# A change to a kernel

A Trainium2 kernel in raw Bass. Each change is traced through the code before it is run; then its result is given, and at the end why.

## The inputs

The reference program's inputs, by name, type and shape:

~~~text
x: float32 [12500, 256]
src: int32 [200000]
dst: int32 [200000]
L0_gnn_W_neigh: float32 [256, 256]
L0_gnn_W_self: float32 [256, 256]
L0_gnn_b_self: float32 [256]
L1_gnn_W0: float32 [256, 256]
L1_gnn_al0: float32 [4, 64]
L1_gnn_ar0: float32 [4, 64]
L1_gnn_b0: float32 [256]
L1_gnn_W1: float32 [256, 256]
L1_gnn_al1: float32 [4, 64]
L1_gnn_ar1: float32 [4, 64]
L1_gnn_b1: float32 [256]
~~~

## The kernel

This version passes the check below. Parts that the changes do not touch are left out, as marked.

~~~python
from contextlib import ExitStack
from dataclasses import dataclass
import concourse.bass as bass
from concourse import mybir
F32 = mybir.dt.float32
I32 = mybir.dt.int32
ACT = mybir.ActivationFunctionType
ALU = mybir.AluOpType
AX = mybir.AxisListType
P = 128
NODES, D, EDGES = 12500, 256, 200000
HEADS, HD = 4, 64
NT = -(-NODES // P)
NPAD = NT * P
NTAB = NPAD + 2 * P
LAST_ROWS = NODES - (NT - 1) * P
CT = 16
CE = CT * P
SLOTS = 3
NCH = -(-EDGES // CE)
# ... lines 21 to 25 left out
QUADS, QT = 4, 4
QE = QT * P
ROWS = HEADS * CT
TURN = 1024
AW = HEADS * (HD + 1)
ROW = AW + HEADS
ACC_TILES = NT + 2
GROUP, HALF = 14, 7
NG = NT // GROUP
# ... lines 35 to 39 left out
PAD_NODE = NPAD - 1
REC = 2 * CT + 2 * QUADS
# ... lines 42 to 56 left out
        return self.by(-1)
def gnn_kernel(nc, x, src, dst, w_neigh, w_self, b_self,
               w0, al0, ar0, b0, w1, al1, ar1, b1, out):
    ctx = ExitStack()
    with ctx:
        def sb(name, shape, dt=F32):
            return ctx.enter_context(nc.sbuf_tensor(name, shape, dt))
        def pb(name, shape):
# ... lines 65 to 80 stand in the diff
        h0_tab = dram("h0_tab", (NPAD, D))
        z_tab = dram("z_tab", (NTAB, ROW))
        x1_tab = dram("x1_tab", (NTAB, D))
        hin_tab = dram("hin_tab", (NTAB, D))
        rec_tab = dram("rec_tab", (NCH + 1, P, REC), I32)
        pen_rows = dram("pen_rows", (NCH, HEADS, CT, P + 2))
        chain_tab = dram("chain_tab", (NCH, 2 * CT))
        base_tab = dram("base_tab", (NCH, QUADS), I32)
        turn_tab = dram("turn_tab", (NCH, QUADS), I32)
# ... lines 90 to 97 left out
        base_row = sb("base_row", [1, (NCH + 1) * QUADS], I32)
        rounds_i = sb("rounds_i", [1, 2], I32)
        ident = sb("ident", [P, P])
        lanes = sb("lanes", [P, P])
        lane_col = sb("lane_col", [P, 1])
        tile_mask = sb("tile_mask", [ROWS, CT])
        head_mask = sb("head_mask", [ROWS, HEADS])
        head_rows = sb("head_rows", [HEADS, ROWS])
        first_rows = sb("first_rows", [ROWS, HEADS])
        one_c = sb("one_c", [P, 1])
        eps_c = sb("eps_c", [P, 1])
        w_self_neigh = sb("w_self_neigh", [P, 4, D])
        wsT, wnT = w_self_neigh[:, 0:2, :], w_self_neigh[:, 2:4, :]
# ... lines 111 to 117 left out
        wz = [sb(f"wz{i}", [P, 2, D + 2 * HEADS]) for i in range(2)]
        attn = [sb(f"attn{i}", [P, 2, 2 * HEADS]) for i in range(2)]
        bias = [sb(f"bias{i}", [P, D]) for i in range(3)]
# ... lines 121 to 126 left out
        pen = soft_buf(ROWS, SLOTS * (P + 2)).rearrange("p (s c) -> p s c", s=SLOTS)
# ... lines 128 to 142 left out
        stats = sb("stats", [P, GROUP, 6])
        mvg = sb("mvg", [P, GROUP, 2])
        rstd = sb("rstd", [P, GROUP])
        nbias = sb("nbias", [P, GROUP])
# ... lines 147 to 159 left out
        flat = slots[:, :, :, :].rearrange("p a b c -> p (a b c)")
        H = HALF * D
        in_a = flat[:, 0:2 * H].rearrange("p (s t d) -> p s t d", s=2, t=HALF)
        in_b = flat[:, 2 * H:4 * H].rearrange("p (s t d) -> p s t d", s=2, t=HALF)
        z_out = flat[:, 4 * H:4 * H + 2 * HALF * ROW].rearrange("p (s t d) -> p s t d", s=2, t=HALF)
        hot = onehot[:, :, :, :].rearrange("p a b c -> p (a b c)")
# ... lines 166 to 168 left out
        accf = acc[:, :]
        def loop(eng, start, end):
            return nc.Fori(start, end, engines=bass.OrderedEngineSet([eng.engine]), hint_back_edge=True)
        def acc_cols(tile, lo, n):
            return accf[:, bass.ds(tile * AW + lo, n)]
        pair = [pb(f"pair{i}", [P, 2, 512]) for i in range(2)]
        banks = [pair[i // 2][:, i % 2, :] for i in range(BANKS)]
        ps_x = pb("ps_x", [P, 512])
        ps_w = pb("ps_w", [P, 512])
# ... lines 178 to 184 left out
        pool_turn = sem("pool_turn")
        dve_turn = sem("dve_turn")
        pe_turn = sem("pe_turn")
        sp_turn = sem("sp_turn")
# ... lines 189 to 193 left out
        d_i = edge_buf(CE + 2, I32)
        s_i = edge_buf(CE, I32)
        d_f = edge_buf(CE + 2)
        s_f = edge_buf(CE)
        start_f = edge_buf(CE + 1)
        pen_f = edge_buf(CE + 1)
        ch_f = edge_buf(2 * CT)
        lane_ei = edge_buf(CE, I32)
        over_i = edge_buf(CE, I32)
        b_turn = edge_buf(QUADS, I32)
        turn_f = edge_buf(CE)
        lane_f = edge_buf(CE)
        b_first = edge_buf(QUADS, I32)
        b_last = edge_buf(QUADS, I32)
        span_i = edge_buf(QUADS, I32)
        span_f = edge_buf(QUADS)
# ... lines 210 to 228 stand in the diff
                pool.memset(ident[:, :], 0.0)
                pool.memset(er_nodes[:, :], 0.0)
                pool.memset(base_row[:, NCH * QUADS:], 0)
                pool.memset(one_c[:, :], 1.0)
                pool.memset(eps_c[:, :], LN_EPS)
                pool.memset(zero_c[:, :], 0.0)
                pool.iota(cap_i, [[1, NCH]], base=-1, channel_multiplier=0)
# ... lines 236 to 324 stand in the diff
                                                       w[:, a, b * P:b * P + P], ident[:, :])
                    last.then_inc(s_wt, 1)
                    if kind == "Z":
                        pe.wait_ge(s_wc, n + 1)
                        if to:
                            pe.wait_ge(s_mk, to)
                        for a in range(2):
                            for b in range(2):
# ... lines 333 to 342 stand in the diff
                    ins.then_inc(s_ev, 1)
                    dve.wait_ge(s_ev, step[0])
                V.tensor_copy(s_f, s_i)
                V.tensor_single_scalar(b_first, d_i[:, 1:1 + CE:QE], 7, op=ALU.logical_shift_right)
                V.tensor_single_scalar(b_turn, d_i[:, 1:1 + CE:QE], P - 1, op=ALU.bitwise_and)
                firsts = d_i[:, 1:1 + CE:QE]
                V.tensor_tensor(span_i, d_last, firsts, ALU.subtract)
# ... lines 350 to 355 left out
                V.tensor_scalar(pen_f, start_f, NEG, None, ALU.mult)
                V.tensor_tensor(ch_f[:, 0:CT], d_f[:, P:CE + 1:P], d_f[:, 0:CE:P], ALU.not_equal)
                then(V.tensor_tensor(ch_f[:, CT:2 * CT], d_f[:, 1:CE + 1:P], d_f[:, P + 1:CE + 2:P], ALU.not_equal))
                V.tensor_scalar(ch_f, ch_f, NEG, None, ALU.mult)
                V.tensor_single_scalar(b_last, span_i, 7, op=ALU.logical_shift_right)
                then(V.tensor_single_scalar(over_i, over_i, 7, op=ALU.logical_shift_right))
                V.tensor_copy(span_f, b_last)
# ... lines 363 to 420 stand in the diff
                    to, done = ((rec_stage_i[:, 0:NCH, 0:CT], s_sT), (rec_stage[:, 0:NCH, CT:2 * CT], s_dT))[j % 2]
                    V.tensor_copy(to[:, :, j // 2],
                                  pair[j % 2][:, 0, 0:NCH]).then_inc(done, 1)
# ... lines 424 to 431 stand in the diff
                for w, op in enumerate((ALU.is_le, ALU.is_gt)):
                    V.tensor_scalar(rec_stage[:, 0:NCH, 2 * CT + w:REC:2],
                                    turn_bf.rearrange("p (c q) -> p c q", q=QUADS),
                                    lane_col[:, 0:1], None, op).then_inc(s_side, 1)
                row = [0]
                def then(ins):
# ... lines 438 to 444 stand in the diff
                keep = rows[:, 6 * P:6 * P + 4]
                V.memset(twos, float(PAIRS))
                V.memset(upto[0][:, 0:1], 0.0)
                V.memset(upto[1][:, 0:1], 0.0)
                for m in range(PAIRS):
                    V.memset(slot_row[:, PAIRS * NCH + m:PAIRS * NCH + m + 1], NT + m)
                then(V.tensor_copy(cap, cap_i))
# ... lines 452 to 462 left out
                then(V.tensor_scalar(rounds_i[:, 1:2], left[:, 0:1], 1.0, None, ALU.add))
                for m in range(PAIRS):
                    for i in range(2):
                        to = (ready, last_row[:, m:PAIRS * NCH:PAIRS])[i]
                        then(V.tensor_tensor(room, upto[i][:, 1:], upto[i][:, 0:NCH], ALU.subtract))
                        then(V.tensor_scalar(room, room, float(m), None, ALU.is_gt))
                        then(V.tensor_scalar(to, upto[i][:, 0:NCH], float(-NT), None, ALU.add))
# ... lines 470 to 573 stand in the diff
            def sm(n, count=None):
                s[n] = (stage_sem(f"agg_{n}") if count is None else
                        [stage_sem(f"agg_{n}{i}") for i in range(count)])
            for n in ("onehot", "sums", "added", "wz0", "base"):
                sm(n)
            sm("rec", UNROLL)
            s["rows"] = [sem(f"{name}_rows{i}") for i in range(SLOTS)]
# ... lines 581 to 597 left out
            with nc.Block() as block:
                @block.vector
                def _(dve):
                    if not gat:
                        nc.vector.memset(slots[:, :, :, D:D + 1], 1.0)
                        nc.vector.memset(node_z[:, :, :], 1.0)
                    else:
                        nc.vector.memset(er_x[:, :], 0.0)
                @block.gpsimd
                def _(pool):
                    pool.memset(carry[:, :], NEG)
# ... lines 609 to 627 left out
            def x1_load(sp, tiles):
                for m in range(PAIRS):
                    sp.dma_start(node_in[:, m, :], tile_rows(x1_tab, tiles[m])).then_inc(s["node_xin"], 16)
# ... lines 631 to 748 left out
            with nc.Fori(0, rounds if gat else sage_rounds) as rnd:
# ... lines 750 to 772 left out
                        def load(g, c, peeled, last=False, ahead=True):
                            n = g.n + c
                            k = slot(c)
                            if not peeled:
                                sp.wait_ge(s["added"], 2 * (g.q + QUADS * (c - SLOTS + 1)))
                            if ahead:
                                record_load(n + SLOTS, (c + SLOTS) % UNROLL)
                            if gat:
                                if not peeled:
                                    sp.wait_ge(s["weights"], g.n + c - (SLOTS - 1))
                                sp.dma_start(pen[:, k, :], pen_rows[bass.ds(n, 1), :, :, :]
                                             .rearrange("c h t p -> (c h t) p")).then_inc(s["tables"][k], 16)
                                sp.dma_start(chain_pen[:, k, :], chain_tab[bass.ds(n, 1), :]
                                             .broadcast_to([HEADS, 2 * CT])).then_inc(s["tables"][k], 16)
                            else:
                                self_load(g, c, peeled, last)
# ... lines 789 to 1311 left out
                with nc.Block() as block:
                    @block.vector
                    def _(dve):
# ... lines 1315 to 1322 left out
                        V.tensor_copy(base_row[:, 0:NCH * QUADS], row_f).then_inc(b0_, 1)
                        if not gat:
                            row_n = in_a[0:1, 1, 0:2, :].rearrange("p t d -> p (t d)")
                            V.tensor_scalar(left[:, 0:1], left[:, 0:1], 1.0, None, ALU.subtract).then_inc(b0_, 1)
# ... lines 1327 to 1329 left out
                            for m in range(PAIRS):
                                V.tensor_scalar(row_n[:, m:PAIRS * NCH:PAIRS], last_row[:, m:PAIRS * NCH:PAIRS],
                                                left[:, 1:2], float(NT + m), ALU.mult, ALU.add).then_inc(b0_, 1)
# ... lines 1333 to 1335 left out
                    def _(pool):
                        pool.memset(carry[:, :], NEG)
                        pool.inc_swdge_sem(s["rows"], [16 * CT * u for u in USES], mode="sub")
                clear_stage_sems()
            ends_at = [DONE + m for m in range(PAIRS)]
            s_back = sem(f"{name}_back")
            with nc.Block() as block:
                @block.gpsimd
                def _(pool):
                    pool.iota(lane_i, [[1, P]], base=0, channel_multiplier=0).then_inc(s_back, 1)
                    pool.wait_ge(s_back, 1)
                    pool.tensor_copy(lanes[:, :], lane_i)
                @block.sync
                def _(sp):
                    sp.dma_start(base_row[:, 0:NCH * QUADS], base_tab.rearrange("c q -> (c q)").unsqueeze(0)).then_inc(s_back_d, 16)
                    if not gat:
                        x1_load(sp, ends_at)
                        x1_h_store(sp, 0, ends_at)
                        z_store(sp, 0, ends_at)
                        sp.wait_ge(s["node_xout"], 16 * PAIRS)
                        node_stored(sp, 1)
                    sp.wait_ge(s_back_d, 16 * back_count[0])
                if not gat:
                    @block.vector
                    def _(dve):
                        means(dve, 0, ends_at, True)
                        x1_norm(dve, 0)
                        z_tails(dve, 0, ends_at)
                    @block.tensor
                    def _(pe):
                        mean_transposes(pe, 0, True)
                        mean_products(pe, 0, True)
                        h_transposes(pe, 0)
                        z_products(pe, 0)
                    @block.scalar
                    def _(act):
                        mean_copy(act, 0, True)
                        norm_std(act, 0)
                        norm_relu(act, 0, True)
                        h_copy(act, 0)
                        z_copies(act, 0, True)
            if not gat:
                clear_stage_sems()
        s_back_d = sem("s_back_d")
# ... lines 1380 to 1385 stand in the diff
            s_load = [stage_sem(f"node_load{i}") for i in range(2)]
            s_x1l = [stage_sem(f"node_x1load{i}") for i in range(2)]
            s_hout = [stage_sem(f"node_hout{i}") for i in range(2)]
            s_zout = [stage_sem(f"node_zout{i}") for i in range(2)]
            z_w = None if final else wz[layer]
            ahead = 3
            elu_ahead = ahead - 2 if final else ahead - 1
# ... lines 1393 to 1399 left out
            def lhs_copy(eng, g, j, first):
# ... lines 1401 to 1404 left out
                to, of = lhs[:, j % 2, 0:D], pair[j % 2][:, 0, 0:D]
                (nc.vector.tensor_copy(to, of) if norm else
                 nc.scalar.activation(to, of, ACT.Copy)).then_inc(s["cp"], 1)
            if not norm:
                with nc.Block() as block:
                    @block.vector
                    def _(dve):
                        sums = accf.rearrange("p (t h d) -> p t h d", h=HEADS, d=HD + 1)[:, 0:NT, :, HD]
                        inv = w_inv[:, :].rearrange("p (t h) -> p t h", h=HEADS)
                        nc.vector.tensor_scalar(inv, sums, 1e-30, None, ALU.max).then_inc(s["den"], 1)
                        dve.wait_ge(s["den"], 1)
                        nc.vector.reciprocal(w_inv[:, :], w_inv[:, :])
            with nc.Block() as block:
                @block.sync
                def _(sp):
                    def load(g, half):
                        half_load(sp, x1_tab if norm else hin_tab, in_a, g, half, s_load[half], False)
# ... lines 1422 to 1424 left out
                    def store(g, half, last=False):
# ... lines 1426 to 1431 left out
                        if not final:
                            sp.dma_start(store_rows(hin_tab, g, half), in_b[:, half, :, :]).then_inc(s_hout[half], 16)
                            sp.wait_ge(s["zel"], g * GROUP + half * HALF + HALF)
                            sp.wait_ge(s["z"], g * GROUP + half * HALF + HALF)
                            sp.dma_start(store_rows(z_tab, g, half), z_out[:, half, :, :]).then_inc(s_zout[half], 16)
                        elif not last:
                            sp.dma_start(store_rows(out, g, half), v).then_inc(s_hout[half], 16)
                            load_x1(g + 1, half)
                        elif half == 0:
                            sp.dma_start(store_rows(out, g, half), v).then_inc(s_hout[half], 16)
# ... lines 1442 to 1604 left out
                    def _(pool):
                        with loop(pool, 0, NG) as g:
                            for half in range(2):
                                add_bias(pool, g, half)
# ... lines 1609 to 1642 left out
                    def _(pool):
                        if norm:
                            pool.memset(accf[:, :], 0.0)
                        else:
                            with loop(pool, 0, NG) as g:
                                for half in range(2):
                                    add_bias(pool, g, half)
# ... lines 1650 to 1654 left out
                def _(pool):
                    pool.memset(accf[:, cut:], 0.0)
                @block.vector
                def _(dve):
                    nc.vector.memset(accf[:, 0:cut], 0.0)
# ... lines 1660 to 1664 left out
            def _(dve):
                nc.vector.memset(z_out, 1.0).then_inc(s_ones, 1)
# ... lines 1667 to 1674 left out
def kernel(**inputs):
# ... lines 1676 to 1680 left out
    for name in _INS:
        a = np.ascontiguousarray(inputs[name])
        arrays[f"in_{name}"] = a
        args.append(nc.dram_tensor(f"in_{name}", a.shape, mybir.dt.from_np(a.dtype), kind="ExternalInput").ap())
    args.append(nc.dram_tensor("out", (NODES, D), F32, kind="ExternalOutput").ap())
# ... lines 1686 to 1688 left out
~~~

## The check

Each version is built for the chip and then run in the instruction-level simulator with its race detector on. The run must end, and the outputs must be finite and agree with the reference within bounds. A version can fail by a data race, a semaphore race, a deadlock, NaN or inf, wrong values, a read of memory that it has not written, or a refusal by the build. The simulator fills memory that was never written with NaN and refuses most reads of bytes that still belong to an earlier tile.

## Change 1, to the kernel above

~~~diff
--- before.py
+++ after.py
@@ -65,16 +65,20 @@
             return ctx.enter_context(nc.psum_tensor(name, shape, F32))
         def sem(name):
             return ctx.enter_context(nc.semaphore(name))
-        shared = {}
+        shared, taken = [], {}
         def stage_sem(name):
-            if name not in shared:
-                shared[name] = sem(name)
-            return shared[name]
+            if name not in taken:
+                if len(taken) == len(shared):
+                    shared.append(sem(f"stage{len(taken)}_{name}"))
+                taken[name] = shared[len(taken)]
+            return taken[name]
+        def next_stage():
+            taken.clear()
         def clear_stage_sems():
             with nc.Block() as block:
                 @block.sync
                 def _(sp):
-                    for handle in shared.values():
+                    for handle in shared:
                         sp.sem_clear(handle)
         def dram(name, shape, dt=F32):
             return nc.dram_tensor(name, shape, dt, kind="Internal").ap()
@@ -210,19 +214,61 @@
         span_m = edge_buf(1)
         d_last = edge_buf(QUADS, I32)
         whole, rest = EDGES // CE, EDGES % CE
-        s_pad = sem("s_pad")
-        s_eload = sem("s_eload")
-        s_ev = sem("s_ev")
-        s_estore = sem("s_estore")
-        s_masks = sem("s_masks")
-        s_wload = sem("s_wload")
-        s_wzero = sem("s_wzero")
-        raw = [in_a[:, i, :, :].rearrange("p t d -> p (t d)")[:, 0:2 * D]
-               .rearrange("p (c d) -> p c d", c=2) for i in range(2)]
-        wT = in_b[:, 0, :, :].rearrange("p t d -> p (t d)")[:, 0:2 * D].rearrange("p (c d) -> p c d", c=2)
-        lane_i = in_b[:, 1, 0, 0:P].bitcast(I32)
-        lane_ci = in_b[:, 1, 1, 0:1].bitcast(I32)
-        cap_i = in_b[0:1, 1, 2, 0:NCH].bitcast(I32)
+        s_pad = stage_sem("pad")
+        s_eload = stage_sem("eload")
+        s_ev = stage_sem("ev")
+        s_estore = stage_sem("estore")
+        s_masks = stage_sem("masks")
+        s_wload = stage_sem("wload")
+        s_wzero = stage_sem("wzero")
+        s_ident = stage_sem("ident")
+        s_mk = stage_sem("mk")
+        s_wt = stage_sem("wt")
+        s_wc = stage_sem("wc")
+        s_wv = stage_sem("wv")
+        s_e2 = stage_sem("e2")
+        s_eT = stage_sem("eT")
+        s_sT = stage_sem("sT")
+        s_dT = stage_sem("dT")
+        s_sp = stage_sem("sp")
+        s_src = stage_sem("src")
+        s_side = stage_sem("side")
+        s_row = stage_sem("row")
+        s_pen = stage_sem("pen")
+        s_x = [stage_sem(f"xload{i}") for i in range(4)]
+        s_h0 = [stage_sem(f"h0out{i}") for i in range(4)]
+        s_xz = stage_sem("xz")
+        s_bn = stage_sem("bn")
+        s_agg = stage_sem("agg")
+        s_std = stage_sem("std")
+        s_rs = stage_sem("rs")
+        s_relu = stage_sem("relu")
+        WLOADS = 7 + 4 * HEADS
+        EDGE_STEPS = 6
+        HALVES = 2 * NG
+        ring = flat[:, 0:4 * H].rearrange("p (s t d) -> p s t d", s=4, t=HALF)
+        raw = [hot[:, i * 2 * D:(i + 1) * 2 * D].rearrange("p (c d) -> p c d", c=2) for i in range(2)]
+        wT = hot[:, 4 * D:6 * D].rearrange("p (c d) -> p c d", c=2)
+        lane_i = hot[:, 6 * D:6 * D + P].bitcast(I32)
+        lane_ci = hot[:, 6 * D + P:6 * D + P + 1].bitcast(I32)
+        cap_i = hot[0:1, 6 * D + P + 1:6 * D + P + 1 + NCH].bitcast(I32)
+        turn_b = hot[:, 7 * D:7 * D + NCH * QUADS]
+        turn_bf = hot[:, 7 * D + NCH * QUADS:7 * D + 2 * NCH * QUADS]
+        jobs = [("T", raw[0], wsT), ("T", raw[1], wnT), ("Z", wz[0], 0), ("Z", wz[1], 1)]
+        rec_stage = flat[:, 4 * H:4 * H + (NCH + 1) * REC].rearrange("p (c w) -> p c w", w=REC)
+        rec_stage_i = flat[:, 4 * H:4 * H + (NCH + 1) * REC].bitcast(I32).rearrange("p (c w) -> p c w", w=REC)
+        def half_load(sp, tab, buf, g, half, done, rows_limit):
+            if rows_limit:
+                full = (NT - HALF) * P
+                n = (HALF - 1) * P
+                sp.dma_start(buf[:, half, 0:HALF - 1, :],
+                             tab[full:full + n, :].rearrange("(t p) d -> p t d", p=P)).then_inc(done, 16)
+                sp.dma_start(buf[0:LAST_ROWS, half, HALF - 1, :], tab[full + n:NODES, :]).then_inc(done, 16)
+            else:
+                v = tab[bass.ds((g * 2 + half) * HALF * P, HALF * P), :]
+                sp.dma_start(buf[:, half, :, :], v.rearrange("(t p) d -> p t d", p=P)).then_inc(done, 16)
+        def store_rows(tab, g, half):
+            return tab[bass.ds((g * 2 + half) * HALF * P, HALF * P), :].rearrange("(t p) d -> p t d", p=P)
         with nc.Block() as block:
             @block.gpsimd
             def _(pool):
@@ -236,89 +282,135 @@
                 pool.iota(lane_ci, [[1, 1]], base=0, channel_multiplier=1).then_inc(s_masks, 1)
                 pool.iota(lane_i, [[1, P]], base=0, channel_multiplier=0).then_inc(s_masks, 1)
                 pool.wait_ge(s_masks, 2)
-                pool.tensor_copy(lane_col[:, :], lane_ci)
+                pool.tensor_copy(lane_col[:, :], lane_ci).then_inc(s_ident, 1)
                 pool.affine_select(out=ident[:, :], in_=ident[:, :], compare_op=ALU.not_equal, fill=1.0,
-                                   base=0, pattern=[[-1, P]], channel_multiplier=1)
-                pool.tensor_copy(lanes[:, :], lane_i)
-            @block.vector
-            def _(dve):
-                nc.vector.memset(attn[0][:, :, :], 0.0).then_inc(s_wzero, 1)
-                nc.vector.memset(attn[1][:, :, :], 0.0).then_inc(s_wzero, 1)
-                nc.vector.memset(d_i, PAD_NODE).then_inc(s_pad, 1)
-                nc.vector.memset(d_last, PAD_NODE).then_inc(s_pad, 1)
-                nc.vector.memset(s_i, 0).then_inc(s_pad, 1)
-                dve.wait_ge(s_pad, 1)
-                nc.vector.memset(d_i[0:1, 0:1], -1).then_inc(s_pad, 1)
+                                   base=0, pattern=[[-1, P]], channel_multiplier=1).then_inc(s_ident, 1)
+                pool.tensor_copy(lanes[:, :], lane_i).then_inc(s_ident, 1)
+                pool.wait_ge(s_ev, EDGE_STEPS + 2)
+                pool.wait_ge(s_eT, 2 * CT + 1)
+                pool.wait_ge(s_estore, 48)
+                pool.wait_ge(s_pen, 16 * 3 * HEADS + 16)
+                pool.memset(accf, 0.0).then_inc(s_xz, 1)
             @block.sync
             def _(sp):
-                n = 0
-                for w, to in ((w_self, raw[0]), (w_neigh, raw[1]),
-                              (w0, wz[0][:, :, 0:D]), (w1, wz[1][:, :, 0:D])):
-                    sp.dma_start(to, w.rearrange("(c p) d -> p c d", p=P)).then_inc(s_wload, 16)
-                    n += 16
-                for i, b in enumerate((b_self, b0, b1)):
-                    sp.dma_start(bias[i][:, :], b.unsqueeze(0).broadcast_to([P, D])).then_inc(s_wload, 16)
-                    n += 16
-                sp.wait_ge(s_wzero, 2)
-                with nc.allow_non_contiguous_dma(reason="columns of the attention vectors, once"):
-                    for i, pairs in enumerate(((al0, ar0), (al1, ar1))):
-                        for j, a in enumerate(pairs):
-                            for h in range(HEADS):
-                                lo = (h % 2) * HD
-                                c = j * HEADS + h
-                                sp.dma_start(attn[i][lo:lo + HD, h // 2, c:c + 1],
-                                             a[h, :].unsqueeze(1)).then_inc(s_wload, 16)
-                                n += 16
-                sp.wait_ge(s_pad, 4)
-                rows = bass.AP(tensor=dst.tensor, offset=CE - 1, ap=[[CE, whole - 1], [1, CE + 2]])
-                sp.dma_start(d_i[1:whole, :], rows).then_inc(s_eload, 16)
-                sp.dma_start(d_i[0:1, 1:CE + 2], dst[0:CE + 1].unsqueeze(0)).then_inc(s_eload, 16)
-                sp.dma_start(d_i[whole:whole + 1, 0:rest + 1],
-                             dst[whole * CE - 1:EDGES].unsqueeze(0)).then_inc(s_eload, 16)
-                sp.dma_start(s_i[0:whole, :], src[0:whole * CE].rearrange("(c e) -> c e", e=CE)).then_inc(s_eload, 16)
-                sp.dma_start(s_i[whole:whole + 1, 0:rest], src[whole * CE:EDGES].unsqueeze(0)).then_inc(s_eload, 16)
-                with nc.allow_non_contiguous_dma(reason="an edge per quad, once"):
-                    sp.dma_start(d_last[0:whole, :], bass.AP(tensor=dst.tensor, offset=QE - 1,
-                                                             ap=[[CE, whole], [QE, QUADS]])).then_inc(s_eload, 16)
-                    sp.dma_start(d_last[whole:whole + 1, 0:rest // QE],
-                                 bass.AP(tensor=dst.tensor, offset=whole * CE + QE - 1,
-                                         ap=[[CE, 1], [QE, rest // QE]])).then_inc(s_eload, 16)
-                sp.dma_start(d_last[whole:whole + 1, rest // QE:rest // QE + 1],
-                             dst[EDGES - 1:EDGES].unsqueeze(0)).then_inc(s_eload, 16)
-                sp.wait_ge(s_eload, 128)
-                sp.wait_ge(s_wload, n)
-        s_mk = sem("s_mk")
-        s_wt = sem("s_wt")
-        s_wc = sem("s_wc")
-        s_wv = sem("s_wv")
-        jobs = [("T", raw[0], wsT), ("T", raw[1], wnT), ("Z", wz[0], 0), ("Z", wz[1], 1)]
-        with nc.Block() as block:
-            @block.vector
-            def _(dve):
-                sq = ident[0:ROWS, 0:ROWS]
-                nc.vector.tensor_reduce(out=tile_mask[:, :], in_=sq.rearrange("p (h t) -> p t h", h=HEADS),
-                                        axis=AX.X, op=ALU.add)
-                nc.vector.tensor_reduce(out=head_mask[:, :], in_=sq.rearrange("p (h t) -> p h t", h=HEADS),
-                                        axis=AX.X, op=ALU.add)
-                nc.vector.tensor_copy(head_rows[:, :].rearrange("p (h t) -> p h t", h=HEADS),
-                                      ident[0:HEADS, 0:HEADS].unsqueeze(2).broadcast_to([HEADS, HEADS, CT]))
-                nc.vector.tensor_copy(first_rows[:, :],
-                                      sq.rearrange("p (h t) -> p h t", h=HEADS)[:, :, 0])
-                for n, (kind, _, to) in enumerate(jobs):
-                    dve.wait_ge(s_wt, n + 1)
-                    if n >= 3:
-                        dve.wait_ge(s_wv, n - 2)
-                    view = (to if kind == "T" else wT)[:, :, :]
-                    nc.vector.tensor_copy(view.rearrange("p c d -> p (c d)"), ps_x[:, :]).then_inc(s_wc, 1)
-                    if kind == "Z":
-                        dve.wait_ge(s_wv, to + 1)
-                        nc.vector.tensor_copy(wz[to][:, :, D:D + 2 * HEADS],
-                                              ps_w[:, 0:16].rearrange("p (c a) -> p c a", c=2)).then_inc(s_mk, 1)
+                def half_of(tab, i):
+                    return tab[i * HALF * P:(i + 1) * HALF * P, :].rearrange("(t p) d -> p t d", p=P)
+                def x_load(i):
+                    to, done = ring[:, i % 4, :, :], s_x[i % 4]
+                    if i < HALVES - 1:
+                        sp.dma_start(to, half_of(x, i)).then_inc(done, 16)
+                    else:
+                        n = (HALF - 1) * P
+                        sp.dma_start(to[:, 0:HALF - 1, :], x[i * HALF * P:i * HALF * P + n, :]
+                                     .rearrange("(t p) d -> p t d", p=P)).then_inc(done, 16)
+                        sp.dma_start(to[0:LAST_ROWS, HALF - 1, :], x[i * HALF * P + n:NODES, :]).then_inc(done, 16)
+                def edge_loads():
+                    sp.wait_ge(s_pad, 4)
+                    rows = bass.AP(tensor=dst.tensor, offset=CE - 1, ap=[[CE, whole - 1], [1, CE + 2]])
+                    sp.dma_start(d_i[1:whole, :], rows).then_inc(s_eload, 16)
+                    sp.dma_start(d_i[0:1, 1:CE + 2], dst[0:CE + 1].unsqueeze(0)).then_inc(s_eload, 16)
+                    sp.dma_start(d_i[whole:whole + 1, 0:rest + 1],
+                                 dst[whole * CE - 1:EDGES].unsqueeze(0)).then_inc(s_eload, 16)
+                    sp.dma_start(s_i[0:whole, :], src[0:whole * CE].rearrange("(c e) -> c e", e=CE)).then_inc(s_eload, 16)
+                    sp.dma_start(s_i[whole:whole + 1, 0:rest], src[whole * CE:EDGES].unsqueeze(0)).then_inc(s_eload, 16)
+                    with nc.allow_non_contiguous_dma(reason="an edge per quad, once"):
+                        sp.dma_start(d_last[0:whole, :], bass.AP(tensor=dst.tensor, offset=QE - 1,
+                                                                 ap=[[CE, whole], [QE, QUADS]])).then_inc(s_eload, 16)
+                        sp.dma_start(d_last[whole:whole + 1, 0:rest // QE],
+                                     bass.AP(tensor=dst.tensor, offset=whole * CE + QE - 1,
+                                             ap=[[CE, 1], [QE, rest // QE]])).then_inc(s_eload, 16)
+                    sp.dma_start(d_last[whole:whole + 1, rest // QE:rest // QE + 1],
+                                 dst[EDGES - 1:EDGES].unsqueeze(0)).then_inc(s_eload, 16)
+                def weight_loads():
+                    for w, to in ((w_self, raw[0]), (w_neigh, raw[1]),
+                                  (w0, wz[0][:, :, 0:D]), (w1, wz[1][:, :, 0:D])):
+                        sp.dma_start(to, w.rearrange("(c p) d -> p c d", p=P)).then_inc(s_wload, 16)
+                    for i, b in enumerate((b_self, b0, b1)):
+                        sp.dma_start(bias[i][:, :], b.unsqueeze(0).broadcast_to([P, D])).then_inc(s_wload, 16)
+                    sp.wait_ge(s_wzero, 2)
+                    with nc.allow_non_contiguous_dma(reason="columns of the attention vectors, once"):
+                        for i, pairs in enumerate(((al0, ar0), (al1, ar1))):
+                            for j, a in enumerate(pairs):
+                                for h in range(HEADS):
+                                    lo = (h % 2) * HD
+                                    c = j * HEADS + h
+                                    sp.dma_start(attn[i][lo:lo + HD, h // 2, c:c + 1],
+                                                 a[h, :].unsqueeze(1)).then_inc(s_wload, 16)
+                def frame_stores():
+                    sp.wait_ge(s_ev, EDGE_STEPS + 2)
+                    sp.dma_start(base_tab, b_first).then_inc(s_estore, 16)
+                    sp.dma_start(turn_tab, b_turn).then_inc(s_estore, 16)
+                    sp.dma_start(chain_tab, ch_f).then_inc(s_estore, 16)
+                def frame_loads():
+                    sp.wait_ge(s_estore, 48)
+                    sp.dma_start(base_row[:, 0:NCH * QUADS],
+                                 base_tab.rearrange("c q -> (c q)").unsqueeze(0)).then_inc(s_e2, 16)
+                    sp.dma_start(turn_b.bitcast(I32), turn_tab.rearrange("c q -> (c q)").unsqueeze(0)
+                                 .broadcast_to([P, NCH * QUADS])).then_inc(s_e2, 16)
+                def pen_stores():
+                    pv = pen_f[:, 0:CE].rearrange("c (t p) -> c t p", p=P)
+                    for h in range(HEADS):
+                        sp.dma_start(pen_rows[:, h, :, 0:P], pv).then_inc(s_pen, 16)
+                        with nc.allow_non_contiguous_dma(reason="a column per tile, once"):
+                            for col in (P, P + 1):
+                                sp.dma_start(pen_rows[:, h, :, col:col + 1],
+                                             pen_f[:, P:CE + 1:P].unsqueeze(2)).then_inc(s_pen, 16)
+                def record_store():
+                    sp.wait_ge(s_sT, CT + 1)
+                    sp.wait_ge(s_dT, CT)
+                    sp.wait_ge(s_side, 2)
+                    sp.dma_start(rec_tab.rearrange("c p w -> p c w"), rec_stage_i).then_inc(s_src, 16)
+                for i in range(4):
+                    x_load(i)
+                edge_loads()
+                weight_loads()
+                between = {1: frame_stores, 2: frame_loads, 4: pen_stores, 8: record_store}
+                for i in range(HALVES):
+                    sp.wait_ge(s_relu, HALF * i + HALF)
+                    sp.dma_start(half_of(h0_tab, i), ring[:, i % 4, :, :]).then_inc(s_h0[i % 4], 16)
+                    if 1 <= i and i + 3 < HALVES:
+                        sp.wait_ge(s_h0[(i - 1) % 4], 16 * ((i - 1) // 4) + 16)
+                        x_load(i + 3)
+                    if i in between:
+                        between[i]()
+                sp.wait_ge(s_xz, 1)
+                for tab in (x1_tab, hin_tab):
+                    sp.dma_start(tab[NPAD:NTAB, :].rearrange("(t p) d -> p t d", p=P),
+                                 accf[:, 0:2 * D].rearrange("p (t d) -> p t d", t=2)).then_inc(s_src, 16)
+                for i in range(4):
+                    sp.wait_ge(s_h0[i], 16 * ((HALVES - 1 - i) // 4) + 16)
+                sp.wait_ge(s_src, 48)
+            @block.scalar
+            def _(act):
+                for i in range(HALVES):
+                    t0 = i % 2 * HALF
+                    act.wait_ge(s_agg, HALF * i + HALF)
+                    nc.scalar.activation(rstd[:, t0:t0 + HALF], mvg[:, t0:t0 + HALF, 1], ACT.Sqrt,
+                                         bias=eps_c[:, 0:1]).then_inc(s_std, 1)
+                    act.wait_ge(s_rs, 2 * i + 2)
+                    for j in range(HALF):
+                        nc.scalar.activation(ring[:, i % 4, j, :], ring[:, i % 4, j, :], ACT.Relu,
+                                             bias=nbias[:, t0 + j:t0 + j + 1],
+                                             scale=rstd[:, t0 + j:t0 + j + 1]).then_inc(s_relu, 1)
             @block.tensor
             def _(pe):
+                pe.wait_ge(s_ident, 3)
+                pe.wait_ge(s_ev, EDGE_STEPS + 2)
+                for j in range(2 * CT):
+                    t = j // 2
+                    buf = (s_f, lane_f)[j % 2]
+                    lo = t * P
+                    if j >= 2:
+                        pe.wait_ge((s_sT, s_dT)[j % 2], j // 2 + 1 - j % 2)
+                    nc.tensor.transpose(pair[j % 2][:, 0, 0:NCH], buf[:, lo:lo + P],
+                                        ident[0:NCH, 0:NCH]).then_inc(s_eT, 1)
+                nc.tensor.transpose(ps_x[0:1, 0:NCH], span_m, ident[0:NCH, 0:NCH]).then_inc(s_eT, 1)
                 for n, (kind, w, to) in enumerate(jobs):
                     if n:
                         pe.wait_ge(s_wc, n)
+                    else:
+                        pe.wait_ge(s_sp, 1)
+                        pe.wait_ge(s_wload, 16 * WLOADS)
                     for a in range(2):
                         for b in range(2):
                             last = nc.tensor.transpose(ps_x[:, b * D + a * P:b * D + a * P + P],
@@ -333,10 +425,42 @@
                                 last = nc.tensor.matmul(ps_w[:, a * 8:a * 8 + 8], wT[:, b, a * P:a * P + P],
                                                         attn[to][:, b, :], start=(b == 0), stop=(b == 1))
                         last.then_inc(s_wv, 1)
-        with nc.Block() as block:
             @block.vector
             def _(dve):
                 V = nc.vector
+                def half_stats(i):
+                    t0 = i % 2 * HALF
+                    dve.wait_ge(s_x[i % 4], 16 * (i // 4) + 16 + (16 if i == HALVES - 1 else 0))
+                    for j in range(HALF):
+                        V.bn_stats(stats[:, t0 + j, :], ring[:, i % 4, j, :]).then_inc(s_bn, 1)
+                    dve.wait_ge(s_bn, HALF * i + HALF)
+                    for j in range(HALF):
+                        V.bn_aggr(mvg[:, t0 + j, :], stats[:, t0 + j, :]).then_inc(s_agg, 1)
+                    dve.wait_ge(s_std, i + 1)
+                    V.reciprocal(rstd[:, t0:t0 + HALF], rstd[:, t0:t0 + HALF]).then_inc(s_rs, 1)
+                    dve.wait_ge(s_rs, 2 * i + 1)
+                    V.scalar_tensor_tensor(out=nbias[:, t0:t0 + HALF], in0=mvg[:, t0:t0 + HALF, 0], scalar=-1.0,
+                                           in1=rstd[:, t0:t0 + HALF], op0=ALU.mult, op1=ALU.mult).then_inc(s_rs, 1)
+                V.memset(d_i, PAD_NODE).then_inc(s_pad, 1)
+                V.memset(d_last, PAD_NODE).then_inc(s_pad, 1)
+                V.memset(s_i, 0).then_inc(s_pad, 1)
+                dve.wait_ge(s_pad, 1)
+                V.memset(d_i[0:1, 0:1], -1).then_inc(s_pad, 1)
+                V.memset(attn[0][:, :, :], 0.0).then_inc(s_wzero, 1)
+                V.memset(attn[1][:, :, :], 0.0).then_inc(s_wzero, 1)
+                half_stats(0)
+                half_stats(1)
+                dve.wait_ge(s_ident, 3)
+                sq = ident[0:ROWS, 0:ROWS]
+                nc.vector.tensor_reduce(out=tile_mask[:, :], in_=sq.rearrange("p (h t) -> p t h", h=HEADS),
+                                        axis=AX.X, op=ALU.add)
+                nc.vector.tensor_reduce(out=head_mask[:, :], in_=sq.rearrange("p (h t) -> p h t", h=HEADS),
+                                        axis=AX.X, op=ALU.add)
+                nc.vector.tensor_copy(head_rows[:, :].rearrange("p (h t) -> p h t", h=HEADS),
+                                      ident[0:HEADS, 0:HEADS].unsqueeze(2).broadcast_to([HEADS, HEADS, CT]))
+                nc.vector.tensor_copy(first_rows[:, :],
+                                      sq.rearrange("p (h t) -> p h t", h=HEADS)[:, :, 0])
+                dve.wait_ge(s_eload, 128)
                 step = [0]
                 def then(ins):
                     step[0] += 1
@@ -363,58 +487,10 @@
                 then(V.tensor_copy(turn_f, over_i))
                 then(V.tensor_copy(lane_f, lane_ei))
                 V.scalar_tensor_tensor(out=lane_f, in0=turn_f, scalar=-float(TURN), in1=lane_f,
-                                       op0=ALU.mult, op1=ALU.subtract)
-                V.tensor_reduce(out=span_m, in_=span_f, axis=AX.X, op=ALU.max)
-        s_e2 = sem("s_e2")
-        s_eT = sem("s_eT")
-        s_sT = sem("s_sT")
-        s_dT = sem("s_dT")
-        s_sp = sem("s_sp")
-        s_src = sem("s_src")
-        s_side = sem("s_side")
-        s_row = sem("s_row")
-        rec_stage = flat[:, 4 * H:4 * H + (NCH + 1) * REC].rearrange("p (c w) -> p c w", w=REC)
-        rec_stage_i = flat[:, 4 * H:4 * H + (NCH + 1) * REC].bitcast(I32).rearrange("p (c w) -> p c w", w=REC)
-        with nc.Block() as block:
-            @block.sync
-            def _(sp):
-                pv = pen_f[:, 0:CE].rearrange("c (t p) -> c t p", p=P)
-                n = 0
-                for h in range(HEADS):
-                    sp.dma_start(pen_rows[:, h, :, 0:P], pv).then_inc(s_estore, 16)
-                    with nc.allow_non_contiguous_dma(reason="a column per tile, once"):
-                        for col in (P, P + 1):
-                            sp.dma_start(pen_rows[:, h, :, col:col + 1],
-                                         pen_f[:, P:CE + 1:P].unsqueeze(2)).then_inc(s_estore, 16)
-                    n += 48
-                sp.dma_start(chain_tab, ch_f).then_inc(s_estore, 16)
-                sp.dma_start(base_tab, b_first).then_inc(s_estore, 16)
-                sp.dma_start(turn_tab, b_turn).then_inc(s_estore, 16)
-                sp.wait_ge(s_estore, n + 48)
-                row = base_tab.rearrange("c q -> (c q)").unsqueeze(0)
-                sp.dma_start(base_row[:, 0:NCH * QUADS], row).then_inc(s_e2, 16)
-                sp.dma_start(in_a[:, 0, 0:2, :].rearrange("p t d -> p (t d)")[:, 0:NCH * QUADS].bitcast(I32),
-                             turn_tab.rearrange("c q -> (c q)").unsqueeze(0)
-                             .broadcast_to([P, NCH * QUADS])).then_inc(s_e2, 16)
-                sp.wait_ge(s_e2, 32)
-                sp.wait_ge(s_sT, CT + 1)
-                sp.wait_ge(s_dT, CT)
-                sp.wait_ge(s_side, 2)
-                sp.dma_start(rec_tab.rearrange("c p w -> p c w"), rec_stage_i).then_inc(s_src, 16)
-            @block.tensor
-            def _(pe):
-                for j in range(2 * CT):
-                    t = j // 2
-                    buf = (s_f, lane_f)[j % 2]
-                    lo = t * P
-                    if j >= 2:
-                        pe.wait_ge((s_sT, s_dT)[j % 2], j // 2 + 1 - j % 2)
-                    nc.tensor.transpose(pair[j % 2][:, 0, 0:NCH], buf[:, lo:lo + P],
-                                        ident[0:NCH, 0:NCH]).then_inc(s_eT, 1)
-                nc.tensor.transpose(ps_x[0:1, 0:NCH], span_m, ident[0:NCH, 0:NCH]).then_inc(s_eT, 1)
-            @block.vector
-            def _(dve):
-                V = nc.vector
+                                       op0=ALU.mult, op1=ALU.subtract).then_inc(s_ev, 1)
+                V.tensor_reduce(out=span_m, in_=span_f, axis=AX.X, op=ALU.max).then_inc(s_ev, 1)
+                half_stats(2)
+                half_stats(3)
                 V.memset(rec_stage_i[:, NCH, :], 0).then_inc(s_sT, 1)
                 for j in range(2 * CT):
                     dve.wait_ge(s_eT, j + 1)
@@ -424,8 +500,20 @@
                 dve.wait_ge(s_eT, 2 * CT + 1)
                 V.tensor_reduce(out=old[0:1, 0:1], in_=ps_x[0:1, 0:NCH], axis=AX.X, op=ALU.max).then_inc(s_sp, 1)
                 dve.wait_ge(s_sp, 1)
-                turn_b = in_a[:, 0, 0:2, :].rearrange("p t d -> p (t d)")[:, 0:NCH * QUADS]
-                turn_bf = in_a[:, 1, 0:2, :].rearrange("p t d -> p (t d)")[:, 0:NCH * QUADS]
+                half_stats(4)
+                half_stats(5)
+                for n, (kind, _, to) in enumerate(jobs):
+                    dve.wait_ge(s_wt, n + 1)
+                    if n >= 3:
+                        dve.wait_ge(s_wv, n - 2)
+                    view = (to if kind == "T" else wT)[:, :, :]
+                    nc.vector.tensor_copy(view.rearrange("p c d -> p (c d)"), ps_x[:, :]).then_inc(s_wc, 1)
+                    if kind == "Z":
+                        dve.wait_ge(s_wv, to + 1)
+                        nc.vector.tensor_copy(wz[to][:, :, D:D + 2 * HEADS],
+                                              ps_w[:, 0:16].rearrange("p (c a) -> p c a", c=2)).then_inc(s_mk, 1)
+                half_stats(6)
+                half_stats(7)
                 dve.wait_ge(s_e2, 32)
                 V.tensor_copy(turn_bf, turn_b.bitcast(I32)).then_inc(s_sp, 1)
                 dve.wait_ge(s_sp, 2)
@@ -438,7 +526,7 @@
                     row[0] += 1
                     ins.then_inc(s_row, 1)
                     dve.wait_ge(s_row, row[0])
-                rows = in_a[0:1, 1, 2:6, :].rearrange("p t d -> p (t d)")
+                rows = hot[0:1, 2688:2688 + 7 * P]
                 twos, cap, ready = (rows[:, i * P:i * P + NCH] for i in range(3))
                 upto = [rows[:, (3 + i) * P:(3 + i) * P + NCH + 1] for i in range(2)]
                 room = rows[:, 5 * P:5 * P + NCH]
@@ -470,104 +558,13 @@
                         then(V.tensor_tensor(to, to, room, ALU.mult))
                     then(V.tensor_scalar(ready, ready, keep[:, 2:3], float(NT + m), ALU.mult, ALU.add))
                     then(V.tensor_copy(slot_row[:, m:PAIRS * NCH:PAIRS], ready))
-        def half_load(sp, tab, buf, g, half, done, rows_limit):
-            if rows_limit:
-                full = (NT - HALF) * P
-                n = (HALF - 1) * P
-                sp.dma_start(buf[:, half, 0:HALF - 1, :],
-                             tab[full:full + n, :].rearrange("(t p) d -> p t d", p=P)).then_inc(done, 16)
-                sp.dma_start(buf[0:LAST_ROWS, half, HALF - 1, :], tab[full + n:NODES, :]).then_inc(done, 16)
-            else:
-                v = tab[bass.ds((g * 2 + half) * HALF * P, HALF * P), :]
-                sp.dma_start(buf[:, half, :, :], v.rearrange("(t p) d -> p t d", p=P)).then_inc(done, 16)
-        def store_rows(tab, g, half):
-            return tab[bass.ds((g * 2 + half) * HALF * P, HALF * P), :].rearrange("(t p) d -> p t d", p=P)
-        s_x = [sem(f"s_xload{i}") for i in range(2)]
-        s_xz = sem("s_xz")
-        s_h0 = [sem(f"s_h0out{i}") for i in range(2)]
-        s_bn = sem("s_bn")
-        s_agg = sem("s_agg")
-        s_std = sem("s_std")
-        s_rs = sem("s_rs")
-        s_relu = sem("s_relu")
-        with nc.Block() as block:
-            @block.gpsimd
-            def _(pool):
-                pool.memset(in_a[:, :, :, :], 0.0).then_inc(s_xz, 1)
-                pool.memset(accf, 0.0).then_inc(s_xz, 1)
-            @block.sync
-            def _(sp):
-                sp.wait_ge(s_xz, 1)
-                def load(g, half, last=False):
-                    half_load(sp, x, in_a, g, half, s_x[half], last)
-                def store(g, half):
-                    sp.wait_ge(s_relu, g * GROUP + half * HALF + HALF)
-                    sp.dma_start(store_rows(h0_tab, g, half), in_b[:, half, :, :]).then_inc(s_h0[half], 16)
-                load(0, 0)
-                load(0, 1)
-                with loop(sp, 0, NG - 2) as g:
-                    for half in range(2):
-                        store(g, half)
-                        load(g + 1, half)
-                store(NG - 2, 0)
-                load(NG - 1, 0)
-                store(NG - 2, 1)
-                load(NG - 1, 1, last=True)
-                store(NG - 1, 0)
-                store(NG - 1, 1)
-                sp.wait_ge(s_h0[0], 16 * NG)
-                sp.wait_ge(s_h0[1], 16 * NG)
-                sp.wait_ge(s_xz, 2)
-                for tab in (x1_tab, hin_tab):
-                    sp.dma_start(tab[NPAD:NTAB, :].rearrange("(t p) d -> p t d", p=P),
-                                 accf[:, 0:2 * D].rearrange("p (t d) -> p t d", t=2)).then_inc(s_src, 16)
-                sp.wait_ge(s_src, 48)
-            @block.vector
-            def _(dve):
-                V = nc.vector
-                def half_stats(g, half, last=False):
-                    t0 = half * HALF
-                    dve.wait_ge(s_x[half], 16 * g + 16 + (16 if last else 0))
-                    for j in range(HALF):
-                        V.bn_stats(stats[:, t0 + j, :], in_a[:, half, j, :]).then_inc(s_bn, 1)
-                    dve.wait_ge(s_bn, g * GROUP + t0 + HALF)
-                    dve.sem_inc(dve_turn, 1)
-                    for j in range(HALF):
-                        V.bn_aggr(mvg[:, t0 + j, :], stats[:, t0 + j, :]).then_inc(s_agg, 1)
-                    dve.wait_ge(s_std, g * 2 + half + 1)
-                    V.reciprocal(rstd[:, t0:t0 + HALF], rstd[:, t0:t0 + HALF]).then_inc(s_rs, 1)
-                    dve.wait_ge(s_rs, g * 4 + half * 2 + 1)
-                    V.scalar_tensor_tensor(out=nbias[:, t0:t0 + HALF], in0=mvg[:, t0:t0 + HALF, 0], scalar=-1.0,
-                                           in1=rstd[:, t0:t0 + HALF], op0=ALU.mult, op1=ALU.mult).then_inc(s_rs, 1)
-                half_stats(0, 0)
-                half_stats(0, 1)
-                with loop(dve, 1, NG - 1) as g:
-                    for half in range(2):
-                        half_stats(g, half)
-                half_stats(NG - 1, 0)
-                half_stats(NG - 1, 1, last=True)
-            @block.scalar
-            def _(act):
-                def half_relu(g, half, wait_store):
-                    t0 = half * HALF
-                    act.wait_ge(s_agg, g * GROUP + t0 + HALF)
-                    nc.scalar.activation(rstd[:, t0:t0 + HALF], mvg[:, t0:t0 + HALF, 1], ACT.Sqrt,
-                                         bias=eps_c[:, 0:1]).then_inc(s_std, 1)
-                    act.wait_ge(s_rs, g * 4 + half * 2 + 2)
-                    if wait_store:
-                        act.wait_ge(s_h0[half], 16 * g)
-                    for j in range(HALF):
-                        nc.scalar.activation(in_b[:, half, j, :], in_a[:, half, j, :], ACT.Relu,
-                                             bias=nbias[:, t0 + j:t0 + j + 1],
-                                             scale=rstd[:, t0 + j:t0 + j + 1]).then_inc(s_relu, 1)
-                for half in range(2):
-                    half_relu(0, half, False)
-                with loop(act, 1, NG) as g:
-                    for half in range(2):
-                        half_relu(g, half, True)
+                for i in range(8, HALVES):
+                    half_stats(i)
+        clear_stage_sems()
         rounds = nc.values_load(rounds_i[0:1, 0:1], min_val=1, max_val=NT)
         sage_rounds = nc.values_load(rounds_i[0:1, 1:2], min_val=1, max_val=NT + 1)
         def aggregate(name, table, gat):
+            next_stage()
             width = ROW if gat else D
             cols_in = AW if gat else D + 1
             s = {}
@@ -1380,6 +1377,7 @@
         back_count = [1]
         aggregate("sage", h0_tab, False)
         def node_stage(name, norm, layer, final):
+            next_stage()
             s = {n: stage_sem(f"node_{n}") for n in
                  ("h", "tr", "cp", "mm", "z", "zel", "zer", "den", "rec", "div", "res", "bias", "neg", "exp",
                   "elu")}
~~~

### Trace

1. Hunks, in order.
 - Stage semaphores: `shared` becomes a list, `taken` maps names to it, and `next_stage()` empties the map.
 - Setup: semaphores become `stage_sem`; `ring` is four slots over `flat[:, 0:4 * H]`; scratch moves from `in_a`/`in_b` to `hot`; `half_load` and `store_rows` move up.
 - The first block merges five blocks: pool, sync, scalar, tensor and vector now run edge frames, weights and the h0 norm together.
 - `pair`, `ps_x` and `ps_w` are used by tensor and vector; `rec_stage` stays above 4H.
 - `rows` moves to `hot[0:1, 2688:...]`.
 - The old h0 block goes, including `dve.sem_inc(dve_turn, 1)`; `clear_stage_sems()` follows the block; `aggregate` and `node_stage` call `next_stage()`.

2. Stage semaphores. Does a reused handle start at zero? Setup ends its block and then runs `clear_stage_sems()`, which clears every handle in `shared`. `aggregate("sage")` then takes handles from index 0 through `next_stage()`. Within a stage each name has a distinct index. The clears at the ends of later stages are partly left out. The setup boundary itself is closed by the block end and the clear.

3. Scratch in `hot`, with D = 256. `raw` fills 0 to 1024, `wT` 1024 to 1536, `lane_i` 1536 to 1664, `lane_ci` 1664, `cap_i` 1665 to 1763, `turn_b` 1792 to 2184, `turn_bf` 2184 to 2576, and `rows` 2688 to 3584. Nothing overlaps. The declaration of `onehot` is left out, so its size cannot be checked.

4. Ring loads, with NT = 98, NG = 7, HALVES = 14. Halves 0 to 3 load at the start. At i = 1 sync waits `s_h0[0]` >= 16 and loads half 4 into slot 0. At i = 5 it waits `s_h0[0]` >= 32, which the store of half 4 supplies, and loads half 8. At i = 10 it waits `s_h0[1]` >= 48 (stores 1, 5, 9) and loads half 13 with two DMAs. Vector waits `s_x[1]` at 16 * 3 + 16 + 16 = 80, and the loads give 16 * 3 + 32 = 80. The final `s_h0` waits are 64, 64, 48, 48 for 4, 4, 3, 3 stores. All agree.

5. Does the short last tile leave unwritten bytes? LAST_ROWS = 84, so partitions 84 to 127 of slot 1, tile 6 are not loaded at half 13. Halves 1, 5 and 9 filled them, so they hold finite relu results. They reach only the padding rows of `h0_tab`; `out` has 12500 rows. The zeroing by the removed `in_a` memset is not needed against NaN.

6. Ping-pong buffers. Half i writes `nbias` after `s_std` >= i + 1, an increment ScalarE makes on an instruction queued behind the Relus of half i - 2. The Trainium skill (PSUM page) calls the ScalarE queue strict FIFO, so the earlier reads precede it. `s_rs` is 2i + 1 after the reciprocal and 2i + 2 after the product, matching both waits.

7. Sync and vector against each other. At i = 1 `frame_stores` wants `s_ev` >= 8. Vector gets there after `half_stats(1)`, `s_ident` >= 3 and `s_eload` >= 128, which eight DMAs issued earlier supply. Four `then` calls are printed in that section; lines 350 to 355 are left out, so the six of EDGE_STEPS cannot be fully counted. Half 4 loads at i = 1, half 5 at i = 2, halves 6 and 7 at i = 3 and 4, each before sync waits for their relu. `s_e2` reaches 32 from two DMAs at i = 2. `record_store` at i = 8 wants `s_sT` 17, `s_dT` 16, `s_side` 2, all produced before `half_stats(8)`. No cycle here.

8. Tensor side. j = 2 waits `s_sT` >= 2 (memset plus first copy); j = 3 waits `s_dT` >= 1; j = 31 waits `s_dT` >= 15. The span transpose brings `s_eT` to 33. The weights wait for `s_sp` >= 1, so `ps_x` is free, and for `s_wload` >= 16 * 23. The DMAs number 4 + 3 + 16 = 23. The later jobs keep their handshake. Closed.

9. ScalarE's operands. Who writes `eps_c` before `bias=eps_c[:, 0:1]` in the first Sqrt? `pool.memset(eps_c[:, :], LN_EPS)` does, in this same block. ScalarE waits only `s_agg` >= 7 there. That comes from vector's `half_stats(0)`, which waits for `s_x[0]` and its own counts and precedes `dve.wait_ge(s_ident, 3)`. So no printed wait orders the memset with the Sqrt at half 0. Before the change a block boundary stood between them. This access is unordered, although the small memset very likely lands before a half of x has been loaded and reduced.

10. Pool's tail: does each wait get its count? `pool.wait_ge(s_ev, EDGE_STEPS + 2)` is the same target as sync's. `pool.wait_ge(s_eT, 2 * CT + 1)` is 33 and met. `pool.wait_ge(s_estore, 48)` is met by three DMAs: base_tab, turn_tab, chain_tab.

 The next is `pool.wait_ge(s_pen, 16 * 3 * HEADS + 16)`, which is 16 * 3 * 4 + 16 = 208. `s_pen` is created in this change, so only printed lines can raise it. `pen_stores` has, per head, one DMA for `0:P` and two for `(P, P + 1)`, each adding 16: 48 per head, 192 over four heads. It is called once, at i = 4 of `between`.

11. Could another DMA supply the missing 16? The chain_tab store carries `s_estore`; the record store and the two table stores carry `s_src`. Nothing else names `s_pen`. Handle sharing does not help either, because within setup each name has its own handle. The value stops at 192.

12. The consequence: pool never reaches `pool.memset(accf, 0.0).then_inc(s_xz, 1)`. Sync finishes its loop to i = 13 and stops at `sp.wait_ge(s_xz, 1)`. The table stores behind it and `s_src` >= 48 are never reached. The block cannot end, so neither `clear_stage_sems()` nor any aggregation runs.

13. Remaining places. The accf memset is meant to follow every reader of the edge buffers; where `edge_buf` lives is left out. The wait on `dve_turn`, if any, is left out as well. Neither changes step 12.

14. Weighing. Two faults stand. The `s_pen` wait of 208 against 192 increments stops the kernel on every schedule. The unordered `eps_c` read is a rival that the race detector could report earlier in the run, but the memset is short and comes first in practice. The certain fault ranks first: the run is expected to hang in the setup block, with GpSimd on `s_pen` and sync on `s_xz`.

Verdict before the run: it deadlocks (chance of passing: 3 in 100).

### Result

The version failed with a data race.

~~~text
RaceCondition: Single-core race (core 0)
READ(eps_c) without proper synchronization with prior op WRITE(eps_c) which is Pool instruction #9, but this READ is only synchronized with Pool instructions through #4.
Prior Instruction I-56 :  PL Memset out=[dt.float32@eps_c_set:[[1, 128], [1, 1]]] mode=Const constant=925353388 
Current Instruction I-194 : ACT Activation wait:S[stage31_agg]>=7 out=[dt.float32@rstd_set:[[14, 128], [1, 7]]] in=[dt.float32@mvg_set+1:[[28, 128], [2, 7]], dt.float32@eps_c_set:[[1, 128], [1, 1]], 1, 0] func=ActivationFunctionType.Sqrt  update:S[stage32_std]++1
~~~

## Trying a fix

Step 9 found this: Pool #9 (I-56) is the `eps_c` memset and I-194 the first Sqrt, whose `s_agg` >= 7 covers Pool only through #4. ScalarE needs a Pool count issued later, hence `s_ident` >= 3. Step 10's 208 becomes 192 too.

~~~diff
--- before.py
+++ after.py
@@ -290,5 +290,5 @@
                 pool.wait_ge(s_eT, 2 * CT + 1)
                 pool.wait_ge(s_estore, 48)
-                pool.wait_ge(s_pen, 16 * 3 * HEADS + 16)
+                pool.wait_ge(s_pen, 16 * 3 * HEADS)
                 pool.memset(accf, 0.0).then_inc(s_xz, 1)
             @block.sync
@@ -383,4 +383,5 @@
             @block.scalar
             def _(act):
+                act.wait_ge(s_ident, 3)
                 for i in range(HALVES):
                     t0 = i % 2 * HALF
~~~

All three `s_ident` increments come after the `eps_c` memset in Pool's order, and Pool reaches them waiting only for its own `s_masks`, so the new wait adds no cycle. The twelve pen stores give exactly 192, all of which must land before `accf` is cleared. The remaining risks are the six steps partly left out, the placement of the edge buffers, and the removed `dve_turn` increments; these could hide another fault. Chance of passing: 77 in 100.

The patched version passed the check.

The run confirms that the two hunks together pass the check; the patched version was not run on a chip. The patch cures the fault, since ScalarE now has a counted wait on Pool behind the memset. `s_ident` >= 3 also waits for two copies and the `affine_select` that the Sqrt does not need. No run tested the 192 alone, so that hunk rests on the count. That the pen stores must land before `accf` is cleared rests on where `edge_buf` lives, which is left out.

## Why change 1 failed

The old kernel had the Sqrt in a later `nc.Block()`, and that boundary protected the read of `eps_c`. Inside one block the access needs a synchronisation path, whatever the timing; the race report says that the read had none back to Pool #9. The skill's architecture page calls unsynced concurrent access a real hazard, but whether the memset would lose on a chip is not run.

The trace in hindsight. Step 9 reached the cause: "no printed wait orders the memset with the Sqrt at half 0". Step 14 then demoted it because "the memset is short and comes first in practice". That assumed the detector needs the accesses to collide in time, but an access with no ordering path is reported however early the write lands.

The ranking was wrong too. The Sqrt of half 0 waits for the first load, seven `bn_stats` and seven `bn_aggr`, none of which depends on `s_pen`, while Pool's `s_pen` wait blocks only `s_xz`, which sync meets after all fourteen halves. The printed code showed that the race is met before any stall.

Steps 10 to 12 count correctly, but the failing run stopped before it could show that second fault. The patched version removes it with `pool.wait_ge(s_pen, 16 * 3 * HEADS)`. That the old count would hang once the race is mended was not run.

To carry over. When blocks are merged, look for bytes that one engine writes or reads in the old earlier block and another engine reads or writes in the later one, at least one of the two being a write. For each, find a chain of waits, direct or through other engines, from the later access back to the earlier one. Judge a missing chain as a race, not by likely timing.
